# Exact-redo tail: 96 redo columns instead of 128, part of the weight products moved to GpSimd, and the fallback flag computed earlier

A Trainium2 kernel in raw Bass, reviewed for correctness before it was run.

## The reference

~~~python
import numpy as np
import jax
import jax.numpy as jnp
def _softmax(x, axis=-1):
    return jax.nn.softmax(x, axis=axis)
def _gelu(x):
    return jax.nn.gelu(x, approximate=True)
def _silu(x):
    return jax.nn.silu(x)
def _sigmoid(x):
    return jax.nn.sigmoid(x)
def _layernorm(x, axis=-1, eps=1e-05):
    m = jnp.mean(x, axis=axis, keepdims=True)
    v = jnp.var(x, axis=axis, keepdims=True)
    return (x - m) / jnp.sqrt(v + eps)
def _scatter_add(tgt, idx, src, axis=0):
    return tgt.at[idx].add(src)
def _segment_sum(src, seg, n):
    return jax.ops.segment_sum(src, seg, n)
kernel_name = 'mk_adj_resnorm_d2_adj_r2_647af6'
def setup_inputs(seed: int=0):
    np.random.seed(seed)
    _w = jnp.asarray
    def _rec_inputs():
        import jax
        import jax.numpy as jnp
        _gk = jax.random.key(seed)
        x = -0.000929 + 1 * jax.random.normal(jax.random.fold_in(_gk, 1), (4096, 128), jnp.float32)
        _a = jax.random.bernoulli(jax.random.fold_in(_gk, 2), 0.00390625, (4096, 4096))
        adj = _a.astype(jnp.int32)
        return (x, adj)
    x, adj = _rec_inputs()
    def _L0_gnn_setup():
        import jax, jax.numpy as jnp
        import numpy as np
        from jax import lax
        N = 4096
        D = 128
        CHUNK = 128
        key = jax.random.key(seed)
        k1, k2 = jax.random.split(key)
        x = jax.random.normal(k1, (N, D), dtype=jnp.float32)
        adj = jax.random.randint(k2, (N, N), 0, 2, dtype=jnp.int32)
        return {'x': x, 'adj': adj}
    _L0_gnn_all = _L0_gnn_setup()
    _L0_gnn_in = {k: v for k, v in _L0_gnn_all.items() if k in ()}
    del _L0_gnn_all
    def _L1_gnn_setup():
        import jax, jax.numpy as jnp
        import numpy as np
        N = 4096
        IN = 128
        OUT = 128
        THR = 0.0001
        ALPHA = 0.2
        NEG = -1000000000.0
        key = jax.random.key(seed)
        k1, k2, k3, k4 = jax.random.split(key, 4)
        inp = jax.random.normal(k1, (N, IN), jnp.float32)
        W = jax.random.normal(k2, (IN, OUT), jnp.float32) * (1.414 * np.sqrt(2.0 / (IN + OUT)))
        a = jax.random.normal(k3, (2 * OUT, 1), jnp.float32) * (1.414 * np.sqrt(2.0 / (2 * OUT + 1)))
        adj = jax.random.randint(k4, (N, N), 0, 2, jnp.int32)
        return {'input': inp, 'W': W, 'a': a, 'adj': adj, 'M': N}
    _L1_gnn_all = _L1_gnn_setup()
    _L1_gnn_in = {k: v for k, v in _L1_gnn_all.items() if k in ('W', 'a')}
    del _L1_gnn_all
    return {'x': x, 'adj': adj, 'L1_gnn_W': _L1_gnn_in['W'], 'L1_gnn_a': _L1_gnn_in['a']}
def reference(x, adj, L1_gnn_W, L1_gnn_a):
    import jax
    import jax.numpy as jnp
    def _L0_gnn_ref(x, adj):
        import jax, jax.numpy as jnp
        import numpy as np
        from jax import lax
        N = 4096
        D = 128
        CHUNK = 128
        n, d = x.shape
        neg = jnp.finfo(x.dtype).min
        adj_chunks = adj.reshape(n // CHUNK, CHUNK, n)
        def step(carry, a):
            mask = a != 0
            masked = jnp.where(mask[:, :, None], x[None, :, :], neg)
            m = jnp.max(masked, axis=1)
            has_nbr = jnp.any(mask, axis=1)
            out = jnp.where(has_nbr[:, None], m, jnp.zeros((), x.dtype))
            return (carry, out)
        _, out = lax.scan(step, None, adj_chunks)
        return out.reshape(n, d)
    def _L1_gnn_ref(input, W, a, adj, M):
        import jax, jax.numpy as jnp
        import numpy as np
        N = 4096
        IN = 128
        OUT = 128
        THR = 0.0001
        ALPHA = 0.2
        NEG = -1000000000.0
        h = input @ W
        a_src = a[:OUT, 0]
        a_dst = a[OUT:, 0]
        e = jax.nn.leaky_relu((h[:M] @ a_src)[:, None] + (h @ a_dst)[None, :], negative_slope=ALPHA)
        valid = (adj[:M] > 0) & (h.sum(axis=1) != 0)[None, :]
        att = jax.nn.softmax(jnp.where(valid, e, NEG), axis=1)
        att = jnp.where(valid, att, 0.0)
        L = valid.sum(axis=1).astype(h.dtype)
        top = att.max(axis=1)
        attention = jnp.where(att >= THR, att, 0.0) * L[:, None]
        attention = jnp.where((top > THR)[:, None], attention, 0.0)
        h_prime = attention @ h
        return jax.nn.elu(h[:M] + h_prime)
    x = _layernorm(x + _L0_gnn_ref(x, adj), axis=-1)
    x = _layernorm(x + _L1_gnn_ref(x, L1_gnn_W, L1_gnn_a, adj, 4096), axis=-1)
    return x
_drawn_inputs = setup_inputs
def setup_inputs(seed=0):
    import zlib
    import numpy as np
    out = dict(_drawn_inputs(seed))
    spreads = {}
    factors = {}
    for name, (base, spread) in spreads.items():
        noise = np.random.default_rng([zlib.crc32(name.encode()), seed]).standard_normal(out[name].shape)
        drawn = base * np.exp(spread * noise) if base else spread * noise
        out[name] = jnp.asarray(drawn.astype(out[name].dtype))
    for name, factor in factors.items():
        out[name] = (out[name] * factor).astype(out[name].dtype)
    return out
~~~

## The kernel before

This version passed the check below.

Parts that the change does not touch are left out, as marked.

~~~python
from contextlib import ExitStack
import concourse.bass as bass
import concourse.mybir as mybir
ALU = mybir.AluOpType
ACT = mybir.ActivationFunctionType
AX = mybir.AxisListType
F32, BF16, I32, U32 = mybir.dt.float32, mybir.dt.bfloat16, mybir.dt.int32, mybir.dt.uint32
FP8 = mybir.dt.float8e4
P = 128
N = 4096
D = 128
TILES = N // P
GT = 4
GROUPS = TILES // GT
ROWS = GT * P
SEG = 128
SEGS = N // SEG
PAIRS = SEGS // 2
NONE = SEG - 1
QUARTERS = 4
QUARTER = SEGS // QUARTERS
QPAIRS = QUARTER // 2
PARTS = [(0, 6), (6, 12), (12, 18), (18, 24), (24, 28), (28, 32)]
PART = 6
NPARTS = len(PARTS)
BEGUN = 3
ORDER = ([(g, k) for g in range(BEGUN) for k in range(4)] + [(g, k) for k in (4, 5) for g in range(BEGUN)]
         + [(g, k) for g in range(BEGUN, GROUPS) for k in range(NPARTS)])
AT = {part: i for i, part in enumerate(ORDER)}
SEGS_DONE = [sum(PARTS[k][1] - PARTS[k][0] for g, k in ORDER[:i + 1]) for i in range(len(ORDER))]
ENDS = [17, 20, 24, 27, 31, 37, 43, 49]
STEPS_AFTER = 7
RING, WEIGHTS_AHEAD = 5, 4
BATCHES = [(0, 20), (20, 24), (24, 28), (28, 32)]
SHIFT_SEGS = BATCHES[0][1]
BLOCK = 15
BLOCKS = 10
COUNT, REST, PICKS = BLOCKS, BLOCKS + 1, BLOCKS + 2
CODES = BLOCKS + 3
CODE_UNIT = 512.0
EXPONENT = 0x7F800000
TOPK = 16
LEVELS = 3
LIST = 24
DIRECT = 5
EXTRA = 10
SLOTS = DIRECT + EXTRA
ABSENT = -(2.0 ** 64)
HCOLS = D + 5
ZCOL, TCOL, DCOL, VCOL, SCOL = D, D + 1, D + 2, D + 3, D + 4
HPAD = HCOLS + 1
GATE_COL, LEAST_COL, ROW_COL = ZCOL, TCOL, HCOLS
EPS, THR, ALPHA, NEG = 1e-5, 1e-4, 0.2, -1e9
MARGIN = 1.01
STEEP = 3.0
T_SHIFT = 40.0
D_RANGE, S_RANGE = 24.0, 24.0
SHIFT_SLACK = 8.0
CHUNK = 32
CHUNKS = N // CHUNK
DENSE_MAX_STEPS = 6
DENSE_ATTEND_STEPS = 20
CHUNK_STEPS = 2
LATE = [("turns", 2, (2, 3)), ("heads", 4, (3,)), ("route", 13, (1, 2)), ("index", 14, (1, 2))]
WEIGHTS = [("turned_weights", 5), ("weight_sums", 7)]
EARLY = [("shift", 7, 0), ("spread", 10, 0), ("spread", 12, 1)]
TAIL = [("turns", 8), ("heads", 8), ("route", 8), ("index", 8), ("spread", 2), ("turns", 9), ("heads", 9), ("route", 9),
# ... lines 68 to 83 left out
FILL = {use: i for i, use in enumerate(fills())}
TAIL_START = len(FILL) - len(TAIL)
class Steps:
    def __init__(self, eng, sem, per, turn):
        self.eng, self.sem, self.per, self.base, self.k = eng, sem, per, turn * per, 0
    def __call__(self, instruction, passed=None):
        self.k += 1
        instruction.then_inc(self.sem, 1)
        self.eng.wait_ge(self.sem, self.base + self.k)
        if passed is not None:
            self.eng.sem_inc(passed, 1)
# ... lines 95 to 105 left out
def build(nc, x, adj, W, a, out, adjT, x1_all, h_all, d_all, v_all):
    with ExitStack() as ctx:
        def sb(name, shape, dt=F32):
            return ctx.enter_context(nc.sbuf_tensor(name, shape, dt))
        def ps(name, shape):
            return ctx.enter_context(nc.psum_tensor(name, shape, F32))
        def sem(name):
            return ctx.enter_context(nc.semaphore(name))
# ... lines 114 to 167 left out
        C = sb("C", [P, GT, P])
        CT = sb("CT", [P, ROWS])
        G = sb("G", [P, 32, D])
# ... lines 171 to 225 left out
        e4 = G[:, 4:8, :]
        p4 = G[:, 8:12, :]
        y4 = G[:, 12:16, :]
        x1in = G[:, 16:24, :].rearrange("p (b t) d -> p b t d", b=2)
        out4 = G[:, 24:32, :].rearrange("p (b t) d -> p b t d", b=2)
        ex_adj = adj_flat[:, N + N // 2:2 * N].bitcast(BF16)
        ex_one = adj_flat[:, 0:N].rearrange("p (s e) -> p s e", e=P)
        ex_rise = x_flat[:, 0:N].rearrange("p (s e) -> p s e", e=P)
        ex_rho = rho2[:, 0, 0:P]
        ex_inv = rho2[:, 0, P:2 * P]
        ex_x1 = gmax[:, 0, :]
        info = gmax[:, :, :].rearrange("p t d -> p (t d)")[:, D:D + HPAD]
        ex_out = gmax[:, 3, :]
        d_adj = adj_flat[:, 0:N].bitcast(I32)
        d_p = adj_flat[:, N:2 * N]
        d_bias, d_rows, d_z = at_flat[:, 0:N], at_flat[:, 0:N], at_flat[:, N:2 * N]
# ... lines 242 to 333 left out
        ex_loaded = [sem(f"ex_loaded{c}") for c in range(QUARTERS)]
        ex_rows = sem("ex_rows")
        ex_diag_ready = sem("ex_diag_ready")
        ex_spread = sem("ex_spread")
        ex_rho_ready = sem("ex_rho_ready")
        ex_scaled = sem("ex_scaled")
        ex_step = sem("ex_step")
        ex_cols_ready = sem("ex_cols_ready")
        ex_turned = sem("ex_turned")
        ex_w_ready = sem("ex_w_ready")
        ex_summed = sem("ex_summed")
        ex_u_ready = sem("ex_u_ready")
        neg_ready = sem("neg_ready")
# ... lines 347 to 415 left out
        def _(sp):
# ... lines 417 to 448 left out
            def load_at(i):
                g, k = ORDER[i]
                s0, s1 = PARTS[k]
                if i < RING:
                    for q in range(i * PART // QUARTER, min(((i + 1) * PART - 1) // QUARTER, QUARTERS - 1) + 1):
                        sp.wait_ge(coded, (GROUPS - 1) * QUARTERS + q + 1)
                        sp.wait_ge(at_stored[q], 16 * GROUPS)
                else:
# ... lines 457 to 508 left out
                    sp.dma_start(d_x, x1_t[t]).then_inc(e_tile_loaded, 16)
                    sp.dma_start(h_own, h_t[t]).then_inc(e_tile_loaded, 16)
                    sp.wait_ge(e_y_ready, t + 1)
                    sp.dma_start(out_t[t], d_x1).then_inc(e_out_stored, 16)
                    sp.wait_ge(e_out_stored, 16 * (t + 1))
                    sp.sem_inc(sp_passed, 1)
            sp.wait_ge(ex_stored, 16)
            sp.wait_ge(flag_ready, 1)
            with sp.If(sp.value_load(flag_int[0:1, 0:1], min_val=0, max_val=1) > 0):
                dense()
        @block.gpsimd
        def _(pool):
            def load_adj(g, k):
                if g >= GROUPS:
                    return
# ... lines 524 to 529 left out
            pool.iota(before[:, :], [[-1, P]], base=0, channel_multiplier=1,
                      allow_small_or_imprecise_dtypes=True).then_inc(consts_pool, 1)
            pool.iota(part_id[:, :], [[0, 1]], base=0, channel_multiplier=1,
                      allow_small_or_imprecise_dtypes=True).then_inc(consts_pool, 1)
            pool.iota(code_val[:, :], [[-BLOCK, BLOCKS - 1]], base=0, channel_multiplier=1,
                      allow_small_or_imprecise_dtypes=True).then_inc(consts_pool, 1)
            pool.iota(block_id[:, :], [[1, BLOCKS]], base=0, channel_multiplier=0,
                      allow_small_or_imprecise_dtypes=True).then_inc(consts_pool, 1)
            pool.iota(seg16[:, :, :], [[16, SEGS], [0, BLOCKS]], base=0, channel_multiplier=0,
                      allow_small_or_imprecise_dtypes=True).then_inc(consts_pool, 1)
            pool.iota(place_iota[:, :], [[1, P]], base=1 - P, channel_multiplier=0,
                      allow_small_or_imprecise_dtypes=True).then_inc(consts_pool, 1)
            pool.iota(row_id[:, :], [[P, TILES]], base=0, channel_multiplier=1,
                      allow_small_or_imprecise_dtypes=True).then_inc(consts_pool, 1)
            pool.wait_ge(adj_first, 16)
            pool.dma_start(adj_in[:, 0, :, half:2 * half], adj_g[0][:, :, half:2 * half]).then_inc(adj_loaded[0], 16)
# ... lines 546 to 587 left out
            for c in range(QUARTERS):
                pool.indirect_dma_start(
                    out=ex_adj[:, c * QUARTER * SEG:(c + 1) * QUARTER * SEG], out_offset=None,
                    in_=adj_q, in_offset=bass.IndirectOffsetOnAxis(ap=exact_idx[:, c:c + 1], axis=0)).then_inc(ex_loaded[c], 16)
            pool.wait_ge(ex_listed, 2)
            pool.wait_ge(x1_stored, 16 * GROUPS)
            pool.indirect_dma_start(
                out=ex_x1, out_offset=None, in_=x1_all,
                in_offset=bass.IndirectOffsetOnAxis(ap=exact_idx[:, QUARTERS:QUARTERS + 1], axis=0)).then_inc(ex_rows, 16)
            pool.wait_ge(ex_out_ready, 1)
            pool.wait_ge(out_stored[0], 16 * (GROUPS // 2))
            pool.wait_ge(out_stored[1], 16 * (GROUPS // 2))
            pool.indirect_dma_start(
                out=out, out_offset=bass.IndirectOffsetOnAxis(ap=exact_idx[:, QUARTERS + 1:QUARTERS + 2], axis=0),
                in_=ex_out, in_offset=None, bounds_check=N - 1, oob_is_err=False).then_inc(ex_stored, 16)
            pool.wait_ge(ex_stored, 16)
        @block.scalar
        def _(act):
            def copy_turned_weights():
                b = wait_fill(act, ("turned_weights", 0, 0))
                nc.scalar.copy(wT[:, :], psS[:, b, 0:P]).then_inc(free[b], 1)
            def copy_weight_sums():
                b = wait_fill(act, ("weight_sums", 0, 0))
                nc.scalar.copy(w_aug[:, DCOL:HCOLS], psS[:, b, 0:3]).then_inc(free[b], 1)
            def split(k, i):
                s0, s1 = k * QUARTER, (k + 1) * QUARTER
                if i == 1:
                    act.wait_ge(split_rest, k + 1)
                if i == 2:
                    act.wait_ge(split_rest2, k + 1)
                nc.scalar.copy(x_split[:, i, s0:s1, :], xs[:, s0:s1, :]).then_inc((split_high, split_mid, split_low)[i], 1)
            def evict(p):
                if p >= GROUPS * PAIRS:
# ... lines 621 to 623 left out
                if g and u % QPAIRS == 0:
                    act.wait_ge(coded, (g - 1) * QUARTERS + u // QPAIRS + 1)
                    act.wait_ge(at_stored[u // QPAIRS], 16 * g)
                nc.scalar.copy(at[:, 2 * u:2 * u + 2, :], turn_home, saturate=True).then_inc(at_ready, 1)
            def heat(g, s):
                n = g * SEGS + s
                act.wait_ge(ranked, n + 1)
                if n >= 4:
                    act.wait_ge(hot_used, n - 3)
                nc.scalar.activation(hot[:, n % 4, :], psR[:, n % 2, :], ACT.Relu, bias=is_none[:, :]).then_inc(hot_ready, 1)
            def copy_codes(q):
                g, k = q // QUARTERS, q % QUARTERS
# ... lines 636 to 638 left out
                nc.scalar.copy(codes_of[g % 2][:, :, k * QUARTER:(k + 1) * QUARTER, :].rearrange("p t s c -> p t (s c)"),
                               psC[:, 0:GT * QUARTER * CODES].rearrange("p (t c) -> p t c", t=GT)).then_inc(codes_copied, 1)
            def copy_turns(g):
                b = wait_fill(act, ("turns", g, 0))
# ... lines 643 to 665 left out
            def scales(n):
# ... lines 667 to 672 left out
                nc.scalar.activation(h_f[:, s0:s1, TCOL], h_seg[:, s0:s1, DCOL], ACT.Exp, bias=cols[:, 2:3],
                                     scale=ALPHA - STEEP).then_inc(cols_ready, 1)
            def spread_rho(g):
                if g < BEGUN:
                    b = wait_fill(act, ("spread", g, 0))
                    from_ps, done = regions(("spread", g, 0))[0], free[b]
                else:
                    act.wait_ge(s_spread, g - BEGUN + 1)
                    act.wait_ge(relu_ready, SEGS_DONE[AT[g - 3, NPARTS - 1]])
                    from_ps, done = psS[:, 0, 0:ROWS], rho_ready
                nc.scalar.activation(rho[g % 3], from_ps, ACT.Exp, bias=cols[:, 3:4], scale=1.0 - ALPHA).then_inc(done, 1)
            def relu_part(i):
                g, k = ORDER[i]
# ... lines 686 to 700 left out
                for s in range(s0, s1):
                    nc.scalar.activation(home[:, s - s0, :], rho[g % 3], ACT.Relu, bias=minus1[:, :],
                                         scale=r_col[:, s:s + 1]).then_inc(relu_ready, 1)
            for g in range(GROUPS):
                for u in range(PAIRS):
# ... lines 706 to 732 left out
            def logs(g):
                act.wait_ge(zt_ready, g + 1)
                nc.scalar.activation(lnzt[:, :, :], zt[:, :, :], ACT.Ln, bias=zero1[:, :]).then_inc(lnzt_ready, 1)
            def uexp(g):
                act.wait_ge(neg_ready, g + 1)
                nc.scalar.activation(e4, e4, ACT.Exp, bias=zero1[:, :]).then_inc(uexp_ready, 1)
            def deviation1(g):
                act.wait_ge(var1_ready, g + 1)
                nc.scalar.sqrt(std[:, :], mv[:, :, 1]).then_inc(std1_ready, 1)
            for i in range(len(ORDER) + STEPS_AFTER):
# ... lines 743 to 764 left out
                for g in range(GROUPS):
                    if g >= BEGUN and i == AT[g, 0] - 3:
                        spread_rho(g)
                    if i == ENDS[g] + 1:
                        logs(g)
                        uexp(g)
                    if i == ENDS[g] + 2:
                        deviation1(g)
            act.wait_ge(ex_spread, 1)
            nc.scalar.copy(ex_inv, psS[:, 0, 0:P])
            nc.scalar.activation(ex_rho, psS[:, 0, P:2 * P], ACT.Exp, bias=cols[:, 3:4], scale=1.0 - ALPHA
                                 ).then_inc(ex_rho_ready, 1)
            act.wait_ge(ex_cols_ready, 1)
            act.wait_ge(ex_scaled, 1)
            for c in range(1, QUARTERS):
                for s in range(c * QUARTER, (c + 1) * QUARTER):
                    nc.scalar.mul(ex_one[:, s, :], ex_inv, h_f[:, s, ZCOL:ZCOL + 1])
                    last = nc.scalar.mul(ex_rise[:, s, :], ex_rho, rf_col[:, s:s + 1])
                last.then_inc(ex_rho_ready, 1)
            act.wait_ge(ex_neg_ready, 1)
            nc.scalar.activation(e4[:, 0, :], e4[:, 0, :], ACT.Exp, bias=zero1[:, :]).then_inc(ex_uexp_ready, 1)
            act.wait_ge(ex_var_ready, 1)
            nc.scalar.sqrt(std[:, 0:1], mv[:, 0, 1:2]).then_inc(ex_std_ready, 1)
            def dense():
                with act.Fori(0, TILES) as t:
                    act.wait_ge(d_var_ready, t + 1)
                    nc.scalar.sqrt(d_std, d_mv[:, 1:2]).then_inc(d_std_ready, 1)
                    act.wait_ge(d_x1_turned, t + 1)
                    nc.scalar.copy(d_x1T, psT[:, 0, 0:P]).then_inc(d_x1T_copied, 1)
                    act.wait_ge(d_h_ready, t + 1)
                    nc.scalar.copy(d_hh, psR[:, 0, 0:D])
                    nc.scalar.copy(s_all[:, bass.ds(t, 1)], psR[:, 0, SCOL:SCOL + 1])
                    nc.scalar.copy(d_h[:, 0:1], psR[:, 0, DCOL:DCOL + 1])
                    nc.scalar.activation(sgn, psR[:, 0, VCOL:VCOL + 1], ACT.Sign).then_inc(act_step, 1)
                    act.wait_ge(act_step, t + 1)
                    nc.scalar.square(d_h[:, 1:2], sgn).then_inc(d_h_saved, 1)
                with act.Fori(0, TILES) as t:
                    act.wait_ge(e_logits_ready, t + 1)
                    nc.scalar.activation(d_p, d_z, ACT.Exp, bias=nmx, accum_out=zs).then_inc(e_exp_ready, 1)
                    for c in range(TILES):
                        act.wait_ge(e_turned, TILES * t + c + 1)
                        nc.scalar.copy(d_wT[c % 2], psT[:, 0, 0:P]).then_inc(e_turn_copied, 1)
                    act.wait_ge(e_neg_ready, t + 1)
                    nc.scalar.activation(d_uexp, d_uneg, ACT.Exp).then_inc(e_uexp_ready, 1)
                    act.wait_ge(e_var_ready, t + 1)
                    nc.scalar.sqrt(d_std, d_mv[:, 1:2]).then_inc(e_std_ready, 1)
            act.wait_ge(ex_stored, 16)
            act.wait_ge(flag_ready, 1)
            with act.If(act.value_load(flag_int[0:1, 0:1], min_val=0, max_val=1) > 0):
                dense()
        @block.tensor
        def _(pe):
            def turn(p):
                if p >= GROUPS * PAIRS:
                    return
# ... lines 820 to 1003 left out
            def weigh(i):
# ... lines 1005 to 1007 left out
                if k == 0:
# ... lines 1009 to 1013 left out
                    elif g == 2:
                        pe.wait_ge(codes_copied, GROUPS * QUARTERS)
                        pe.wait_ge(at_ready, GROUPS * PAIRS)
                    else:
# ... lines 1018 to 1080 left out
                        count_suspects(g)
                    if i == ENDS[g] + 4:
                        list_suspects(g)
            pe.wait_ge(ex_diag_ready, 1)
            nc.tensor.matmul(psS[:, 0, 0:2 * P], ones[:, :], spread3[:, 0:2, :].rearrange("p k c -> p (k c)"),
                             start=True, stop=True).then_inc(ex_spread, 1)
            pe.wait_ge(u_ready, GROUPS)
            def ex_turn(c):
                pe.wait_ge(ex_loaded[c], 16)
                for s in range(QUARTER):
                    mm = nc.tensor.transpose(ex_turn_home[c][:, s, :], ex_adj[:, (c * QUARTER + s) * SEG:
                                                                            (c * QUARTER + s + 1) * SEG], ident_bf[:, :])
                mm.then_inc(ex_turned, 1)
            def ex_weigh(c):
                pe.wait_ge(ex_w_ready, c + 1)
                for s in range(c * QUARTER, (c + 1) * QUARTER):
                    mm = nc.tensor.matmul(psR[:, 0, 0:D], ex_rise[:, s, :], h_seg[:, s, 0:D], start=(s == 0),
                                          stop=(s == SEGS - 1))
                if c == QUARTERS - 1:
                    mm.then_inc(ex_summed, 1)
            ex_turn(0)
            ex_turn(1)
            ex_weigh(0)
            ex_turn(2)
            ex_weigh(1)
            ex_turn(3)
            ex_weigh(2)
            ex_weigh(3)
            pe.wait_ge(flag_ready_cols, 1)
            nc.tensor.matmul(psC[:, 0:4], ones[:, :], flag_cols[:, :], start=True, stop=True).then_inc(flag_spread, 1)
            def dense():
                with pe.Fori(0, TILES) as t:
                    pe.wait_ge(d_x1_ready, t + 1)
                    nc.tensor.transpose(psT[:, 0, 0:P], d_x1, ident[:, :]).then_inc(d_x1_turned, 1)
                    pe.wait_ge(d_x1T_copied, t + 1)
                    nc.tensor.matmul(psR[:, 0, 0:HCOLS], d_x1T, w_aug[:, :], start=True, stop=True
# ... lines 1117 to 1119 left out
                with pe.Fori(0, TILES) as t:
                    pe.wait_ge(e_weights_ready, t + 1)
                    for c in range(TILES):
                        pe.wait_ge(e_turn_copied, TILES * t + c + 1)
                        nc.tensor.transpose(psT[:, 0, 0:P], d_p[:, c * P:(c + 1) * P], ident[:, :]
                                            ).then_inc(e_turned, 1)
                        pe.wait_ge(e_turn_copied, TILES * t + c + 2)
                        mm = nc.tensor.matmul(psR[:, 0, 0:D], d_wT[c % 2], h_rows[:, c, :],
                                              start=(c == 0), stop=(c == TILES - 1))
                    mm.then_inc(e_sum_ready, 1)
            pe.wait_ge(ex_stored, 16)
            pe.wait_ge(flag_ready, 1)
            with pe.If(pe.value_load(flag_int[0:1, 0:1], min_val=0, max_val=1) > 0):
                dense()
        @block.vector
        def _(dve):
            V = nc.vector
            own_t = Tally(dve, dve_step)
            mark, after = own_t.mark, own_t.after
            V.memset(xs[96:P, 0:QUARTER, :], ABSENT).then_inc(x_blank, 1)
            V.memset(ones[:, :], 1.0).then_inc(consts_dve, 1)
            V.memset(two_ones[:, :], 1.0).then_inc(consts_dve, 1)
            V.memset(a3[:, 1:2], 1.0).then_inc(consts_dve, 1)
# ... lines 1143 to 1151 left out
            dve.wait_ge(consts_pool, 7)
            V.tensor_scalar(ident[:, :], before[:, :], 0.0, None, ALU.is_equal).then_inc(consts_dve, 1)
            V.tensor_scalar(is_none[:, :], part_id[:, :], float(NONE), None, ALU.is_equal)
            V.tensor_scalar(is_row[:, 0:1], part_id[:, :], 0.0, None, ALU.is_equal)
            V.tensor_scalar(is_row[:, 1:2], part_id[:, :], 1.0, None, ALU.is_equal)
            V.tensor_scalar(is_source[:, :], part_id[:, :], float(NONE), None, ALU.is_lt).then_inc(consts_dve, 1)
            dve.wait_ge(consts_dve, 5)
            V.tensor_scalar(before[:, :], before[:, :], 0.0, None, ALU.is_lt).then_inc(consts_dve, 1)
            dve.wait_ge(consts_dve, 6)
            V.tensor_copy(ident_bf[:, :], ident[:, :])
# ... lines 1162 to 1200 left out
            def best(g, u):
                b = wait_fill(dve, ("select", g, u))
                if u == 0:
                    if g:
                        after(merge_mark[0])
                    V.tensor_copy(acc_flat, psS[:, b, :]).then_inc(free[b], 1)
                else:
                    dve.wait_ge(free[last_max[0][0]], last_max[0][1])
                    V.tensor_tensor(acc_flat, acc_flat, psS[:, b, :], ALU.max).then_inc(free[b], 1)
                last_max[0] = (b, FILL["select", g, u] // 2 + 1)
            def join(g):
# ... lines 1212 to 1217 left out
            def count(g):
                dve.wait_ge(codes_copied, (g + 1) * QUARTERS)
                tiles = slice(g * GT, (g + 1) * GT)
                V.tensor_reduce(deg[:, tiles], codes_of[g % 2][:, :, :, COUNT], AX.X, ALU.add)
# ... lines 1222 to 1416 left out
            for g in range(GROUPS):
                for u in range(PAIRS):
# ... lines 1419 to 1450 left out
                    if g == GROUPS - 1:
                        if u == 5:
                            V.tensor_copy(ws_rep[:, :], w_aug[:, SCOL:SCOL + 1].to_broadcast([P, P])).then_inc(w_aug_ready, 1)
                        if u == 6:
                            wait_taken(dve, "heads", GROUPS - 1)
# ... lines 1456 to 1471 left out
            def take_sums(g):
# ... lines 1473 to 1489 left out
                dve.wait_ge(u_ready, g + 1)
                V.tensor_scalar(e4, u4, 0.0, None, ALU.min).then_inc(neg_ready, 1)
                V.tensor_scalar(p4, u4, 0.0, None, ALU.max).then_inc(dve_step, 1)
                own_t.n += 1
# ... lines 1494 to 1507 left out
            def elu_norm(g):
# ... lines 1509 to 1521 left out
                V.tensor_scalar(mv[:, :, 1], mv[:, :, 1], EPS, None, ALU.add).then_inc(var1_ready, 1)
            def finish(g):
                dve.wait_ge(std1_ready, g + 1)
                a = mark(V.reciprocal(rstd[:, :], std[:, :]))
# ... lines 1526 to 1532 left out
            def place_suspects(g):
# ... lines 1534 to 1543 left out
                V.tensor_tensor(C[:, :, :], place_iota[:, :].unsqueeze(1).to_broadcast([P, GT, P]),
                                sus_at[:, :].unsqueeze(2).to_broadcast([P, GT, P]), ALU.is_equal
                                ).then_inc(suspects_placed, 1)
                V.tensor_tensor(base[:, 0:1], base[:, 0:1], psS[:, 1, GT:GT + 1], ALU.add).then_inc(suspects_taken, 1)
            def take_list(g):
                dve.wait_ge(suspects_listed, g + 1)
                if g:
                    V.tensor_tensor(info, info, psS[:, 1, 8:8 + HPAD], ALU.add).then_inc(suspects_taken, 1)
                else:
                    V.tensor_copy(info, psS[:, 1, 8:8 + HPAD]).then_inc(suspects_taken, 1)
            for i in range(len(ORDER) + STEPS_AFTER):
                if i < len(ORDER):
                    mask_part(i)
                if i == 0:
                    normalise(GROUPS - 3)
                    count(GROUPS - 1)
                    make_lists(GROUPS - 2, 2)
                    scale_part(2)
                    top_keys(GROUPS - 1, 0)
                    top_keys(GROUPS - 1, 1)
# ... lines 1564 to 1631 left out
            V.tensor_scalar(exact_idx[:, 0:QUARTERS], place_iota[:, P - QUARTERS:P], exact_at[:, 0:1],
                            float(QUARTERS * N + QUARTERS - 1), ALU.add, ALU.add).then_inc(ex_listed, 1)
            after(c)
            V.tensor_scalar(exact_idx[:, QUARTERS:QUARTERS + 1], exact_at[:, 1:2], float(N), None, ALU.add
                            ).then_inc(ex_listed, 1)
            after(b)
            a = mark(V.reciprocal(exact_at[:, 2:3], ex_least[:, :]))
            after(a)
            V.tensor_scalar(spread3[:, 0, :], ident[:, :], exact_at[:, 2:3], None, ALU.mult).then_inc(ex_diag_ready, 1)
            finish(GROUPS - 1)
            dve.wait_ge(ex_rho_ready, 1)
            a = mark(V.tensor_tensor(ex_rho, ex_rho, ex_inv, ALU.mult))
            after(a)
            dve.sem_inc(ex_scaled, 1)
            ex = Tally(dve, ex_step)
            def of_sources(cols_of, c):
                return cols_of[:, c * QUARTER:(c + 1) * QUARTER].unsqueeze(2).to_broadcast([P, QUARTER, P])
            def of_rows(row):
                return row.unsqueeze(1).to_broadcast([P, QUARTER, P])
            def quarter(home, c):
                return home[:, c * QUARTER:(c + 1) * QUARTER, :]
            def ex_products():
                ex.mark(V.tensor_tensor(quarter(ex_rise, 0), of_rows(ex_rho), of_sources(rf_col[:, :], 0), ALU.mult))
                ex.mark(V.tensor_tensor(quarter(ex_one, 0), of_rows(ex_inv), of_sources(h_f[:, :, ZCOL], 0), ALU.mult))
            def ex_weights(c):
                if c:
                    dve.wait_ge(ex_rho_ready, c + 1)
                else:
                    ex.after(ex.n)
                a = ex.mark(V.tensor_tensor(quarter(ex_rise, c), quarter(ex_rise, c), quarter(ex_one, c), ALU.max))
                ex.after(a)
                ex.mark(V.scalar_tensor_tensor(out=quarter(ex_one, c), in0=quarter(ex_rise, c), scalar=1.0,
                                               in1=quarter(ex_rise, c), op0=ALU.is_ge, op1=ALU.mult))
            def ex_mask(c, done):
                dve.wait_ge(ex_turned, c + 1)
                ex.after(done)
                V.tensor_tensor(quarter(ex_rise, c), quarter(ex_one, c), ex_turn_home[c], ALU.mult).then_inc(ex_w_ready, 1)
            ex_products()
            ex_weights(0)
            done = [ex.n]
            ex_weights(1)
            done.append(ex.n)
            ex_mask(0, done[0])
            ex_weights(2)
            done.append(ex.n)
            ex_mask(1, done[1])
            ex_weights(3)
            done.append(ex.n)
            ex_mask(2, done[2])
            ex_mask(3, done[3])
            a = ex.mark(V.tensor_tensor(exact_at[:, 3:4], ex_least[:, :], info[:, GATE_COL:GATE_COL + 1], ALU.mult))
            dve.wait_ge(ex_rows, 16)
            dve.wait_ge(ex_summed, 1)
            ex.after(a)
            V.scalar_tensor_tensor(out=u4[:, 0, :], in0=psR[:, 0, 0:D], scalar=exact_at[:, 3:4], in1=info[:, 0:D],
                                   op0=ALU.mult, op1=ALU.add).then_inc(ex_u_ready, 1)
            dve.wait_ge(ex_u_ready, 1)
            V.tensor_scalar(e4[:, 0, :], u4[:, 0, :], 0.0, None, ALU.min).then_inc(ex_neg_ready, 1)
            a = ex.mark(V.tensor_scalar(p4[:, 0, :], u4[:, 0, :], 0.0, None, ALU.max))
            dve.wait_ge(ex_uexp_ready, 1)
# ... lines 1692 to 1701 left out
            V.tensor_scalar(mv[:, 0, 1:2], mv[:, 0, 1:2], EPS, None, ALU.add).then_inc(ex_var_ready, 1)
            dve.wait_ge(ex_std_ready, 1)
            a = ex.mark(V.reciprocal(rstd[:, 0:1], std[:, 0:1]))
            ex.after(a)
            V.tensor_scalar(ex_out, y4[:, 0, :], mv[:, 0, 0:1], rstd[:, 0:1], ALU.subtract, ALU.mult
                            ).then_inc(ex_out_ready, 1)
            def check(i, *args, **kw):
                return mark(V.tensor_scalar(chk[:, i:i + 1], *args, **kw))
            V.tensor_reduce(chk[:, 2:3], pick_count[:, :], AX.X, ALU.add)
            V.tensor_reduce(chk[:, 3:4], list_sums[:, :, 0], AX.X, ALU.add)
            V.tensor_reduce(chk[:, 4:5], list_sums[:, :, 1], AX.X, ALU.add)
            V.tensor_reduce(chk[:, 10:11], rest_count[:, :], AX.X, ALU.add)
            V.tensor_reduce(chk[:, 5:6], over_sums[:, :], AX.X, ALU.add)
            V.tensor_reduce(chk[:, 7:8], deg[:, :], AX.X, ALU.min)
            V.tensor_scalar(junk[:, :, :].rearrange("p t c -> p (t c)")[:, 0:SEGS], h_seg[:, :, VCOL], 0.0, 0.0,
                            ALU.is_equal, ALU.add, accum_out=chk[:, 8:9])
            a = mark(V.tensor_scalar(chk[:, 0:1], chk[:, 0:1], D_RANGE, None, ALU.is_gt))
            V.tensor_scalar(chk[:, 1:2], chk[:, 1:2], S_RANGE, None, ALU.is_gt)
            V.tensor_scalar(chk[:, 11:12], chk[:, 11:12], SHIFT_SLACK, None, ALU.is_gt)
            a = mark(V.tensor_scalar(chk[:, 9:10], base[:, 0:1], float(P), None, ALU.is_gt))
            after(a)
            a = mark(V.tensor_scalar(chk[:, 7:8], chk[:, 7:8], 0.5, None, ALU.is_lt))
            after(a)
            V.tensor_tensor(flag_cols[:, 0:1], chk[:, 3:4], chk[:, 10:11], ALU.subtract)
            V.tensor_scalar(flag_cols[:, 1:2], chk[:, 2:3], float(TILES * SEGS), None, ALU.add)
            V.tensor_tensor(chk[:, 4:5], chk[:, 4:5], chk[:, 5:6], ALU.add)
            V.tensor_tensor(chk[:, 7:8], chk[:, 7:8], chk[:, 8:9], ALU.add)
            V.tensor_tensor(chk[:, 9:10], chk[:, 9:10], chk[:, 11:12], ALU.add)
            a = mark(V.tensor_tensor(chk[:, 0:1], chk[:, 0:1], chk[:, 1:2], ALU.add))
            after(a)
            V.tensor_tensor(flag_cols[:, 2:3], chk[:, 4:5], chk[:, 7:8], ALU.add)
            V.tensor_tensor(flag_cols[:, 3:4], chk[:, 0:1], chk[:, 9:10], ALU.add).then_inc(flag_ready_cols, 1)
            dve.wait_ge(flag_spread, 1)
            V.tensor_scalar(flag[:, :], psC[:, 0:4], 0.0, None, ALU.not_equal).then_inc(flag_checked, 1)
            dve.wait_ge(flag_checked, 1)
            V.reduce_max(flag1[:, :], flag[:, :], axis=AX.X).then_inc(flag_checked, 1)
            dve.wait_ge(flag_checked, 2)
            V.tensor_copy(flag_int[:, :], flag1[:, :]).then_inc(flag_ready, 1)
            def dense_max(t):
                step = Steps(dve, d_max_step, DENSE_MAX_STEPS, t)
                dve.wait_ge(d_tile_loaded, 32 * (t + 1))
                V.tensor_scalar(d_bias, d_adj, 0.0, ABSENT, ALU.is_equal, ALU.mult)
                V.memset(d_acc, ABSENT)
                step(V.tensor_scalar(d_sum, d_adj, 0.0, 0.0, ALU.not_equal, ALU.add, accum_out=cnt))
                step(V.tensor_scalar(d_has, cnt, 1.0, None, ALU.min), dve_passed)
                with dve.Fori(0, CHUNKS // 2) as c:
                    for b in range(2):
# ... lines 1749 to 1752 left out
                        V.tensor_tensor(summed_, d_chunks[b].rearrange("p (j d) -> p j d", d=D),
                                        d_bias[:, bass.ds((c * 2 + b) * CHUNK, CHUNK)].unsqueeze(2)
                                        .to_broadcast([P, CHUNK, D]), ALU.add).then_inc(d_chunk_used, 1)
                        dve.wait_ge(d_chunk_used, chunk + 3)
                        link(V.tensor_reduce(d_max, d_sum.rearrange("p (j d) -> p d j", d=D), AX.X, ALU.max))
# ... lines 1758 to 1764 left out
                step(V.reciprocal(d_rstd, d_std))
                V.tensor_scalar(d_x1, d_y0, d_mv[:, 0:1], d_rstd, ALU.subtract, ALU.mult).then_inc(d_x1_ready, 1)
                step.end()
            def dense_attend(t):
# ... lines 1769 to 1788 left out
                step(V.tensor_tensor(d_u, d_hsum, h_own, ALU.add))
                V.tensor_scalar(d_uneg, d_u, 0.0, None, ALU.min).then_inc(e_neg_ready, 1)
                step(V.tensor_scalar(d_upos, d_u, 0.0, None, ALU.max))
                dve.wait_ge(e_uexp_ready, t + 1)
# ... lines 1793 to 1798 left out
                step(V.reciprocal(d_rstd, d_std))
                V.tensor_scalar(d_x1, d_y0, d_mv[:, 0:1], d_rstd, ALU.subtract, ALU.mult).then_inc(e_y_ready, 1)
                step.end()
            def dense():
                dve.sem_inc(d_chunk_used, 2)
                with dve.Fori(0, TILES) as t:
                    dense_max(t)
                dve.wait_ge(d_rows_loaded, 48)
                with dve.Fori(0, TILES) as t:
                    dense_attend(t)
            dve.wait_ge(ex_stored, 16)
            dve.wait_ge(flag_ready, 1)
            with dve.If(dve.value_load(flag_int[0:1, 0:1], min_val=0, max_val=1) > 0):
                dense()
_INS = ['x', 'adj', 'L1_gnn_W', 'L1_gnn_a']
def kernel(**inputs):
    import numpy as _np
    import concourse.bacc as _bacc
    from concourse import mybir as _mybir
# ... lines 1818 to 1820 left out
    for name in _INS:
        a = _np.ascontiguousarray(inputs[name])
        arrays[f"in_{name}_dram"] = a
        args.append(nc.dram_tensor(f"in_{name}_dram", a.shape, _mybir.dt.from_np(a.dtype), kind="ExternalInput").ap())
    args.append(nc.dram_tensor("out_0_dram", (N, D), _mybir.dt.float32, kind="ExternalOutput").ap())
    args.append(nc.dram_tensor("adjT_dram", (GROUPS, P, SEGS, ROWS), _mybir.dt.float8e4, kind="Internal").ap())
    for name, cols in ("x1_dram", D), ("h_dram", D), ("d_dram", 1), ("v_dram", 1):
        args.append(nc.dram_tensor(name, (N, cols), _mybir.dt.float32, kind="Internal").ap())
# ... lines 1829 to 1832 left out
~~~

## The change

The tail recomputes a short list of suspect rows exactly and then decides whether the dense fallback must run. This version caps the list at `REDO = 96`, so each redo tensor has 96 columns, and it gives two of the four `ex_one` quarters to GpSimd to relieve ScalarE. The flag's partial sums move into the main loop, its cross-partition sum is issued before the redo transposes, and every engine that branches on the flag loads it before waiting for the last store. The last group's square root and normalisation move behind the redo products, to shorten the critical path.

~~~diff
--- before.py
+++ after.py
@@ -55,8 +55,9 @@
 STEEP = 3.0
 T_SHIFT = 40.0
 D_RANGE, S_RANGE = 24.0, 24.0
 SHIFT_SLACK = 8.0
+REDO = 96
 CHUNK = 32
 CHUNKS = N // CHUNK
 DENSE_MAX_STEPS = 6
 DENSE_ATTEND_STEPS = 20
@@ -228,12 +229,12 @@
         y4 = G[:, 12:16, :]
         x1in = G[:, 16:24, :].rearrange("p (b t) d -> p b t d", b=2)
         out4 = G[:, 24:32, :].rearrange("p (b t) d -> p b t d", b=2)
         ex_adj = adj_flat[:, N + N // 2:2 * N].bitcast(BF16)
-        ex_one = adj_flat[:, 0:N].rearrange("p (s e) -> p s e", e=P)
-        ex_rise = x_flat[:, 0:N].rearrange("p (s e) -> p s e", e=P)
-        ex_rho = rho2[:, 0, 0:P]
-        ex_inv = rho2[:, 0, P:2 * P]
+        ex_one = adj_flat[:, 0:SEGS * REDO].rearrange("p (s e) -> p s e", e=REDO)
+        ex_rise = x_flat[:, 0:SEGS * REDO].rearrange("p (s e) -> p s e", e=REDO)
+        ex_rho = rho2[:, 0, 0:REDO]
+        ex_inv = rho2[:, 0, P:P + REDO]
         ex_x1 = gmax[:, 0, :]
         info = gmax[:, :, :].rearrange("p t d -> p (t d)")[:, D:D + HPAD]
         ex_out = gmax[:, 3, :]
         d_adj = adj_flat[:, 0:N].bitcast(I32)
@@ -336,8 +337,9 @@
         ex_diag_ready = sem("ex_diag_ready")
         ex_spread = sem("ex_spread")
         ex_rho_ready = sem("ex_rho_ready")
         ex_scaled = sem("ex_scaled")
+        ex_one_ready = sem("ex_one_ready")
         ex_step = sem("ex_step")
         ex_cols_ready = sem("ex_cols_ready")
         ex_turned = sem("ex_turned")
         ex_w_ready = sem("ex_w_ready")
@@ -511,11 +513,12 @@
                     sp.wait_ge(e_y_ready, t + 1)
                     sp.dma_start(out_t[t], d_x1).then_inc(e_out_stored, 16)
                     sp.wait_ge(e_out_stored, 16 * (t + 1))
                     sp.sem_inc(sp_passed, 1)
+            sp.wait_ge(flag_ready, 1)
+            flagged = sp.value_load(flag_int[0:1, 0:1], min_val=0, max_val=1)
             sp.wait_ge(ex_stored, 16)
-            sp.wait_ge(flag_ready, 1)
-            with sp.If(sp.value_load(flag_int[0:1, 0:1], min_val=0, max_val=1) > 0):
+            with sp.If(flagged > 0):
                 dense()
         @block.gpsimd
         def _(pool):
             def load_adj(g, k):
@@ -593,8 +596,15 @@
             pool.wait_ge(x1_stored, 16 * GROUPS)
             pool.indirect_dma_start(
                 out=ex_x1, out_offset=None, in_=x1_all,
                 in_offset=bass.IndirectOffsetOnAxis(ap=exact_idx[:, QUARTERS:QUARTERS + 1], axis=0)).then_inc(ex_rows, 16)
+            pool.wait_ge(ex_rho_ready, 1)
+            pool.wait_ge(ex_cols_ready, 1)
+            for c in range(2, QUARTERS):
+                segs = slice(c * QUARTER, (c + 1) * QUARTER)
+                nc.gpsimd.tensor_tensor(ex_one[:, segs, :], ex_inv.unsqueeze(1).to_broadcast([P, QUARTER, REDO]),
+                                        h_f[:, segs, ZCOL].unsqueeze(2).to_broadcast([P, QUARTER, REDO]), ALU.mult
+                                        ).then_inc(ex_one_ready, 1)
             pool.wait_ge(ex_out_ready, 1)
             pool.wait_ge(out_stored[0], 16 * (GROUPS // 2))
             pool.wait_ge(out_stored[1], 16 * (GROUPS // 2))
             pool.indirect_dma_start(
@@ -767,21 +777,23 @@
                         spread_rho(g)
                     if i == ENDS[g] + 1:
                         logs(g)
                         uexp(g)
-                    if i == ENDS[g] + 2:
+                    if i == ENDS[g] + 2 and g < GROUPS - 1:
                         deviation1(g)
             act.wait_ge(ex_spread, 1)
-            nc.scalar.copy(ex_inv, psS[:, 0, 0:P])
-            nc.scalar.activation(ex_rho, psS[:, 0, P:2 * P], ACT.Exp, bias=cols[:, 3:4], scale=1.0 - ALPHA
+            nc.scalar.copy(ex_inv, psS[:, 0, 0:REDO])
+            nc.scalar.activation(ex_rho, psS[:, 0, P:P + REDO], ACT.Exp, bias=cols[:, 3:4], scale=1.0 - ALPHA
                                  ).then_inc(ex_rho_ready, 1)
             act.wait_ge(ex_cols_ready, 1)
             act.wait_ge(ex_scaled, 1)
             for c in range(1, QUARTERS):
                 for s in range(c * QUARTER, (c + 1) * QUARTER):
-                    nc.scalar.mul(ex_one[:, s, :], ex_inv, h_f[:, s, ZCOL:ZCOL + 1])
+                    if c == 1:
+                        nc.scalar.mul(ex_one[:, s, :], ex_inv, h_f[:, s, ZCOL:ZCOL + 1])
                     last = nc.scalar.mul(ex_rise[:, s, :], ex_rho, rf_col[:, s:s + 1])
                 last.then_inc(ex_rho_ready, 1)
+            deviation1(GROUPS - 1)
             act.wait_ge(ex_neg_ready, 1)
             nc.scalar.activation(e4[:, 0, :], e4[:, 0, :], ACT.Exp, bias=zero1[:, :]).then_inc(ex_uexp_ready, 1)
             act.wait_ge(ex_var_ready, 1)
             nc.scalar.sqrt(std[:, 0:1], mv[:, 0, 1:2]).then_inc(ex_std_ready, 1)
@@ -807,11 +819,12 @@
                     act.wait_ge(e_neg_ready, t + 1)
                     nc.scalar.activation(d_uexp, d_uneg, ACT.Exp).then_inc(e_uexp_ready, 1)
                     act.wait_ge(e_var_ready, t + 1)
                     nc.scalar.sqrt(d_std, d_mv[:, 1:2]).then_inc(e_std_ready, 1)
+            act.wait_ge(flag_ready, 1)
+            flagged = act.value_load(flag_int[0:1, 0:1], min_val=0, max_val=1)
             act.wait_ge(ex_stored, 16)
-            act.wait_ge(flag_ready, 1)
-            with act.If(act.value_load(flag_int[0:1, 0:1], min_val=0, max_val=1) > 0):
+            with act.If(flagged > 0):
                 dense()
         @block.tensor
         def _(pe):
             def turn(p):
@@ -1083,8 +1096,10 @@
                         list_suspects(g)
             pe.wait_ge(ex_diag_ready, 1)
             nc.tensor.matmul(psS[:, 0, 0:2 * P], ones[:, :], spread3[:, 0:2, :].rearrange("p k c -> p (k c)"),
                              start=True, stop=True).then_inc(ex_spread, 1)
+            pe.wait_ge(flag_ready_cols, 1)
+            nc.tensor.matmul(psS[:, 1, 0:4], ones[:, :], flag_cols[:, :], start=True, stop=True).then_inc(flag_spread, 1)
             pe.wait_ge(u_ready, GROUPS)
             def ex_turn(c):
                 pe.wait_ge(ex_loaded[c], 16)
                 for s in range(QUARTER):
@@ -1093,9 +1108,9 @@
                 mm.then_inc(ex_turned, 1)
             def ex_weigh(c):
                 pe.wait_ge(ex_w_ready, c + 1)
                 for s in range(c * QUARTER, (c + 1) * QUARTER):
-                    mm = nc.tensor.matmul(psR[:, 0, 0:D], ex_rise[:, s, :], h_seg[:, s, 0:D], start=(s == 0),
+                    mm = nc.tensor.matmul(psR[0:REDO, 0, 0:D], ex_rise[:, s, :], h_seg[:, s, 0:D], start=(s == 0),
                                           stop=(s == SEGS - 1))
                 if c == QUARTERS - 1:
                     mm.then_inc(ex_summed, 1)
             ex_turn(0)
@@ -1105,10 +1120,8 @@
             ex_weigh(1)
             ex_turn(3)
             ex_weigh(2)
             ex_weigh(3)
-            pe.wait_ge(flag_ready_cols, 1)
-            nc.tensor.matmul(psC[:, 0:4], ones[:, :], flag_cols[:, :], start=True, stop=True).then_inc(flag_spread, 1)
             def dense():
                 with pe.Fori(0, TILES) as t:
                     pe.wait_ge(d_x1_ready, t + 1)
                     nc.tensor.transpose(psT[:, 0, 0:P], d_x1, ident[:, :]).then_inc(d_x1_turned, 1)
@@ -1126,11 +1139,12 @@
                         pe.wait_ge(e_turn_copied, TILES * t + c + 2)
                         mm = nc.tensor.matmul(psR[:, 0, 0:D], d_wT[c % 2], h_rows[:, c, :],
                                               start=(c == 0), stop=(c == TILES - 1))
                     mm.then_inc(e_sum_ready, 1)
+            pe.wait_ge(flag_ready, 1)
+            flagged = pe.value_load(flag_int[0:1, 0:1], min_val=0, max_val=1)
             pe.wait_ge(ex_stored, 16)
-            pe.wait_ge(flag_ready, 1)
-            with pe.If(pe.value_load(flag_int[0:1, 0:1], min_val=0, max_val=1) > 0):
+            with pe.If(flagged > 0):
                 dense()
         @block.vector
         def _(dve):
             V = nc.vector
@@ -1550,11 +1564,48 @@
                 if g:
                     V.tensor_tensor(info, info, psS[:, 1, 8:8 + HPAD], ALU.add).then_inc(suspects_taken, 1)
                 else:
                     V.tensor_copy(info, psS[:, 1, 8:8 + HPAD]).then_inc(suspects_taken, 1)
+            def flag_parts():
+                def check(i, *args, **kw):
+                    return mark(V.tensor_scalar(chk[:, i:i + 1], *args, **kw))
+                V.tensor_reduce(chk[:, 2:3], pick_count[:, :], AX.X, ALU.add)
+                V.tensor_reduce(chk[:, 3:4], list_sums[:, :, 0], AX.X, ALU.add)
+                V.tensor_reduce(chk[:, 4:5], list_sums[:, :, 1], AX.X, ALU.add)
+                V.tensor_reduce(chk[:, 10:11], rest_count[:, :], AX.X, ALU.add)
+                V.tensor_reduce(chk[:, 5:6], over_sums[:, :], AX.X, ALU.add)
+                V.tensor_reduce(chk[:, 7:8], deg[:, :], AX.X, ALU.min)
+                V.tensor_scalar(junk[:, :, :].rearrange("p t c -> p (t c)")[:, 0:SEGS], h_seg[:, :, VCOL], 0.0, 0.0,
+                                ALU.is_equal, ALU.add, accum_out=chk[:, 8:9])
+                check(0, chk[:, 0:1], D_RANGE, None, ALU.is_gt)
+                check(1, chk[:, 1:2], S_RANGE, None, ALU.is_gt)
+                a = check(11, chk[:, 11:12], SHIFT_SLACK, None, ALU.is_gt)
+                after(a)
+                a = check(7, chk[:, 7:8], 0.5, None, ALU.is_lt)
+                after(a)
+                V.tensor_tensor(flag_cols[:, 0:1], chk[:, 3:4], chk[:, 10:11], ALU.subtract)
+                V.tensor_scalar(flag_cols[:, 1:2], chk[:, 2:3], float(TILES * SEGS), None, ALU.add)
+                V.tensor_tensor(chk[:, 4:5], chk[:, 4:5], chk[:, 5:6], ALU.add)
+                V.tensor_tensor(chk[:, 7:8], chk[:, 7:8], chk[:, 8:9], ALU.add)
+                a = mark(V.tensor_tensor(chk[:, 0:1], chk[:, 0:1], chk[:, 1:2], ALU.add))
+                after(a)
+                V.tensor_tensor(flag_cols[:, 2:3], chk[:, 4:5], chk[:, 7:8], ALU.add)
+                mark(V.tensor_tensor(chk[:, 0:1], chk[:, 0:1], chk[:, 11:12], ALU.add))
+            def flag_sums():
+                V.scalar_tensor_tensor(out=flag_cols[:, 3:4], in0=base[:, 0:1], scalar=float(REDO), in1=chk[:, 0:1],
+                                       op0=ALU.is_gt, op1=ALU.add).then_inc(flag_ready_cols, 1)
+            def find_flag():
+                dve.wait_ge(flag_spread, 1)
+                V.tensor_scalar(flag[:, :], psS[:, 1, 0:4], 0.0, None, ALU.not_equal).then_inc(flag_checked, 1)
+                dve.wait_ge(flag_checked, 1)
+                V.reduce_max(flag1[:, :], flag[:, :], axis=AX.X).then_inc(flag_checked, 1)
+                dve.wait_ge(flag_checked, 2)
+                V.tensor_copy(flag_int[:, :], flag1[:, :]).then_inc(flag_ready, 1)
             for i in range(len(ORDER) + STEPS_AFTER):
                 if i < len(ORDER):
                     mask_part(i)
+                if i == 36:
+                    flag_parts()
                 if i == 0:
                     normalise(GROUPS - 3)
                     count(GROUPS - 1)
                     make_lists(GROUPS - 2, 2)
@@ -1637,24 +1688,26 @@
             after(b)
             a = mark(V.reciprocal(exact_at[:, 2:3], ex_least[:, :]))
             after(a)
             V.tensor_scalar(spread3[:, 0, :], ident[:, :], exact_at[:, 2:3], None, ALU.mult).then_inc(ex_diag_ready, 1)
-            finish(GROUPS - 1)
+            flag_sums()
             dve.wait_ge(ex_rho_ready, 1)
             a = mark(V.tensor_tensor(ex_rho, ex_rho, ex_inv, ALU.mult))
             after(a)
             dve.sem_inc(ex_scaled, 1)
             ex = Tally(dve, ex_step)
             def of_sources(cols_of, c):
-                return cols_of[:, c * QUARTER:(c + 1) * QUARTER].unsqueeze(2).to_broadcast([P, QUARTER, P])
+                return cols_of[:, c * QUARTER:(c + 1) * QUARTER].unsqueeze(2).to_broadcast([P, QUARTER, REDO])
             def of_rows(row):
-                return row.unsqueeze(1).to_broadcast([P, QUARTER, P])
+                return row.unsqueeze(1).to_broadcast([P, QUARTER, REDO])
             def quarter(home, c):
                 return home[:, c * QUARTER:(c + 1) * QUARTER, :]
             def ex_products():
                 ex.mark(V.tensor_tensor(quarter(ex_rise, 0), of_rows(ex_rho), of_sources(rf_col[:, :], 0), ALU.mult))
                 ex.mark(V.tensor_tensor(quarter(ex_one, 0), of_rows(ex_inv), of_sources(h_f[:, :, ZCOL], 0), ALU.mult))
             def ex_weights(c):
+                if c >= 2:
+                    dve.wait_ge(ex_one_ready, c - 1)
                 if c:
                     dve.wait_ge(ex_rho_ready, c + 1)
                 else:
                     ex.after(ex.n)
@@ -1664,9 +1717,9 @@
                                                in1=quarter(ex_rise, c), op0=ALU.is_ge, op1=ALU.mult))
             def ex_mask(c, done):
                 dve.wait_ge(ex_turned, c + 1)
                 ex.after(done)
-                V.tensor_tensor(quarter(ex_rise, c), quarter(ex_one, c), ex_turn_home[c], ALU.mult).then_inc(ex_w_ready, 1)
+                V.tensor_tensor(quarter(ex_rise, c), quarter(ex_one, c), ex_turn_home[c][:, :, 0:REDO], ALU.mult).then_inc(ex_w_ready, 1)
             ex_products()
             ex_weights(0)
             done = [ex.n]
             ex_weights(1)
@@ -1678,8 +1731,10 @@
             ex_weights(3)
             done.append(ex.n)
             ex_mask(2, done[2])
             ex_mask(3, done[3])
+            find_flag()
+            finish(GROUPS - 1)
             a = ex.mark(V.tensor_tensor(exact_at[:, 3:4], ex_least[:, :], info[:, GATE_COL:GATE_COL + 1], ALU.mult))
             dve.wait_ge(ex_rows, 16)
             dve.wait_ge(ex_summed, 1)
             ex.after(a)
@@ -1704,40 +1759,8 @@
             a = ex.mark(V.reciprocal(rstd[:, 0:1], std[:, 0:1]))
             ex.after(a)
             V.tensor_scalar(ex_out, y4[:, 0, :], mv[:, 0, 0:1], rstd[:, 0:1], ALU.subtract, ALU.mult
                             ).then_inc(ex_out_ready, 1)
-            def check(i, *args, **kw):
-                return mark(V.tensor_scalar(chk[:, i:i + 1], *args, **kw))
-            V.tensor_reduce(chk[:, 2:3], pick_count[:, :], AX.X, ALU.add)
-            V.tensor_reduce(chk[:, 3:4], list_sums[:, :, 0], AX.X, ALU.add)
-            V.tensor_reduce(chk[:, 4:5], list_sums[:, :, 1], AX.X, ALU.add)
-            V.tensor_reduce(chk[:, 10:11], rest_count[:, :], AX.X, ALU.add)
-            V.tensor_reduce(chk[:, 5:6], over_sums[:, :], AX.X, ALU.add)
-            V.tensor_reduce(chk[:, 7:8], deg[:, :], AX.X, ALU.min)
-            V.tensor_scalar(junk[:, :, :].rearrange("p t c -> p (t c)")[:, 0:SEGS], h_seg[:, :, VCOL], 0.0, 0.0,
-                            ALU.is_equal, ALU.add, accum_out=chk[:, 8:9])
-            a = mark(V.tensor_scalar(chk[:, 0:1], chk[:, 0:1], D_RANGE, None, ALU.is_gt))
-            V.tensor_scalar(chk[:, 1:2], chk[:, 1:2], S_RANGE, None, ALU.is_gt)
-            V.tensor_scalar(chk[:, 11:12], chk[:, 11:12], SHIFT_SLACK, None, ALU.is_gt)
-            a = mark(V.tensor_scalar(chk[:, 9:10], base[:, 0:1], float(P), None, ALU.is_gt))
-            after(a)
-            a = mark(V.tensor_scalar(chk[:, 7:8], chk[:, 7:8], 0.5, None, ALU.is_lt))
-            after(a)
-            V.tensor_tensor(flag_cols[:, 0:1], chk[:, 3:4], chk[:, 10:11], ALU.subtract)
-            V.tensor_scalar(flag_cols[:, 1:2], chk[:, 2:3], float(TILES * SEGS), None, ALU.add)
-            V.tensor_tensor(chk[:, 4:5], chk[:, 4:5], chk[:, 5:6], ALU.add)
-            V.tensor_tensor(chk[:, 7:8], chk[:, 7:8], chk[:, 8:9], ALU.add)
-            V.tensor_tensor(chk[:, 9:10], chk[:, 9:10], chk[:, 11:12], ALU.add)
-            a = mark(V.tensor_tensor(chk[:, 0:1], chk[:, 0:1], chk[:, 1:2], ALU.add))
-            after(a)
-            V.tensor_tensor(flag_cols[:, 2:3], chk[:, 4:5], chk[:, 7:8], ALU.add)
-            V.tensor_tensor(flag_cols[:, 3:4], chk[:, 0:1], chk[:, 9:10], ALU.add).then_inc(flag_ready_cols, 1)
-            dve.wait_ge(flag_spread, 1)
-            V.tensor_scalar(flag[:, :], psC[:, 0:4], 0.0, None, ALU.not_equal).then_inc(flag_checked, 1)
-            dve.wait_ge(flag_checked, 1)
-            V.reduce_max(flag1[:, :], flag[:, :], axis=AX.X).then_inc(flag_checked, 1)
-            dve.wait_ge(flag_checked, 2)
-            V.tensor_copy(flag_int[:, :], flag1[:, :]).then_inc(flag_ready, 1)
             def dense_max(t):
                 step = Steps(dve, d_max_step, DENSE_MAX_STEPS, t)
                 dve.wait_ge(d_tile_loaded, 32 * (t + 1))
                 V.tensor_scalar(d_bias, d_adj, 0.0, ABSENT, ALU.is_equal, ALU.mult)
@@ -1805,11 +1828,12 @@
                     dense_max(t)
                 dve.wait_ge(d_rows_loaded, 48)
                 with dve.Fori(0, TILES) as t:
                     dense_attend(t)
+            dve.wait_ge(flag_ready, 1)
+            flagged = dve.value_load(flag_int[0:1, 0:1], min_val=0, max_val=1)
             dve.wait_ge(ex_stored, 16)
-            dve.wait_ge(flag_ready, 1)
-            with dve.If(dve.value_load(flag_int[0:1, 0:1], min_val=0, max_val=1) > 0):
+            with dve.If(flagged > 0):
                 dense()
 _INS = ['x', 'adj', 'L1_gnn_W', 'L1_gnn_a']
 def kernel(**inputs):
     import numpy as _np
~~~

## The check

The check is the build for the chip, then a run in the instruction-level simulator with its race detector on. The run must end, and the outputs must be finite and agree with the reference within bounds. The ways it can end:

A. it passes
B. a data race: two accesses to the same memory (SBUF, PSUM or DRAM) that nothing orders, a PSUM bank conflict among them
C. a semaphore race: a wait that different increments can meet, or an increment or clear that is not ordered with a wait and can change what the wait sees
D. deadlock or hang: instructions wait on each other for ever, whether the build finds the cycle, the simulator stops, or the run times out
E. NaN or inf turns up in an output or on the way
F. wrong values: finite, but they differ from the reference by more than the check allows
G. a read of memory that was never written or still holds another tile's data, or an access out of bounds
H. the build refuses the kernel: no space, an operand or instruction that the hardware rules do not allow, or a check of the builder such as low-precision accumulation
I. the chip stops the program with an error

## The review, before the run

**GpSimd writes of `ex_one` (quarters 2 and 3).**
- The target is `adj_flat` columns 1536 to 3071. `ex_adj` starts at column 6144, so the indirect loads do not overlap it.
- GpSimd waits for `ex_rho_ready` 1. That increment follows `ex_spread` on PE, which follows `ex_diag_ready` on DVE. All main-loop weighing on PE, masking on DVE and ScalarE work is therefore over before the region is reused.
- `ex_inv` is written by the ScalarE copy just before the instruction that increments `ex_rho_ready`. `h_f[:, segs, ZCOL]` is covered by `ex_cols_ready`, the same wait that ScalarE uses.
- DVE rescales `ex_rho` at this time but only reads `ex_inv`, so nothing conflicts.
- `ex_one_ready` gets two increments. `dve.wait_ge(ex_one_ready, c - 1)` asks for 1 and 2.
- `ex_rho_ready` still gets 1+3 increments against waits of 1, 2, 3, 4. ScalarE keeps quarter 1 of `ex_one`, issued before the `last` that signals it.
- All operands are in SBUF, as GpSimd requires.

**Flag matmul in `psS[:, 1, 0:4]`.**
- Bank 1 previously held the suspect counts and list. Their last DVE reads precede `flag_sums`, whose completion gives `flag_ready_cols`.
- ScalarE reads only bank 0 at that time, so there is no bank conflict.
- `find_flag` reads the bank late, after `ex_mask(3)`, so no `ex_turn_home` may lie there. The definition is not shown. PE's `u_ready` wait before the transposes suggests these homes are the weighing banks.

**Deadlock.**
- PE now stops at `flag_ready_cols` before `u_ready`. DVE issues `flag_sums` right after `ex_diag_ready` and before waiting for `ex_rho_ready`, so there is no cycle.
- `deviation1(GROUPS - 1)` needs `var1_ready` from the main loop and then the ex loops, which need `ex_scaled`. DVE sends `ex_scaled` before it reaches `finish`.
- `finish(GROUPS - 1)` then releases the last output store. GpSimd waits for that store only before the scatter.
- The count of `std1_ready` is unchanged.

**Buffers of the last group.** `y4` and `mv` stay untouched between `elu_norm` and the later `finish`, and only `deviation1(GROUPS - 1)` writes `std` there. The redo path overwrites them only after `finish` in DVE order, and ScalarE rewrites `std[:, 0:1]` only after `ex_var_ready`.

**96 of 128 partitions.**
- `psR[0:REDO, 0, 0:D]` covers exactly three quadrants, and `start` leaves the fourth alone.
- The following `scalar_tensor_tensor` still reads all 128 partitions. Partitions 96 to 127 hold old, finite values from earlier full-height matmuls, not unwritten memory.
- Empty slots have zero in `info`, so `exact_at[:, 3:4]` is 0 there and `u4` becomes 0. Their scatter index is expected to fall out of range, with `oob_is_err=False`.
- Broadcast shapes agree: `[P, 8, 96]` everywhere, with `ex_turn_home[c][:, :, 0:REDO]`.
- Slicing the first 96 columns needs suspects placed from 0 upwards. `place_iota` running from 1-P to 0 fits a count with P subtracted for suspects, though the formula is hidden.
- More than 96 suspects raises the flag through `base > REDO` and takes the dense path.

**Early flag parts at `i == 36`.**
- `deg`, the lists and the head columns belong to layer 0 and the heads. Source segments 24 to 31 are consumed by steps 12 to 17, so these are final well before 36.
- `chk` 0, 1 and 11 are written in omitted code and must also be final by then.
- Read-after-write chains inside `flag_parts` are closed by `after(a)`. `base` and `chk[:, 0:1]` in `flag_sums` are separated from their writers by later own-engine waits.

**Flag load.** Each engine that branches on the flag waits for `flag_ready` before `value_load` and for `ex_stored` before the branch. Nothing rewrites `flag_int`.

Least trusted: the early `flag_parts`, because the writers of `chk` 0, 1 and 11 are not visible. Next is the full-height read of `psR` after a 96-row write.

A 0.77, B 0.07, C 0.02, D 0.03, E 0.02, F 0.05, G 0.02, H 0.02, I 0.00

Forecast: A.

## The result

The version passed the check. It also gave the right result on a Trainium2 chip.

## Which parts matter

Each of these was run through the same check:

- the change without its part at lines 811 to 1097 (from `act.wait_ge(ex_stored, 16)`) of the kernel before: was refused by the build ("AssertionError: matmul output partition dimension mismatch: expected 96 (lhsT free dimension), but got 128 /   line 1850, in kernel: build(nc, *args) /   line 827, in build: @block.tensor")
- the change without its part at lines 1668 to 1811 (from `V.tensor_tensor(quarter(ex_rise, c), quarter(ex_one, c), ex_turn_home[`) of the kernel before: was refused by the build ("AssertionError: tensor_tensor free size mismatch: AP[0] has 768 elements per partition, AP[2] has 1024 elements per partition /   line 1882, in kernel: build(nc, *args) /   line 1148, in build: @block.vector")

## Why

The version passes, and it gave the right result on a Trainium2 chip. The places below hold by reading unless a run is named.

**The 96-column shape.** Both runs with a part left out stopped in the build. One reported a matmul output of 128 partitions against an expected 96. The other reported 768 elements per partition against 1024, which is 8 × 96 against 8 × 128. They show that `psR[0:REDO, 0, 0:D]` and `ex_turn_home[c][:, :, 0:REDO]` must change together with the `ex_rise` and `ex_one` views. They say nothing about ordering.

**Rows beyond the new cap.** `flag_sums` tests `base[:, 0:1]` against `float(REDO)`. Had the old `float(P)` stayed, a list of 97 to 128 rows would not have raised the flag through this term, although slots 96 to 127 get no fresh sum. Not run.

**Stale partitions.** `scalar_tensor_tensor(out=u4[:, 0, :], in0=psR[:, 0, 0:D], ...)` still reads 128 partitions, while the new group writes 96. The last quadrant keeps older data. `heat` reads `psR[:, n % 2, :]` over all partitions earlier, so this is not never-written memory.

**ScalarE and VectorE around `finish(GROUPS - 1)`.** On VectorE the code order is now `flag_sums()`, then `dve.sem_inc(ex_scaled, 1)`, the redo products, `find_flag()` and `finish(GROUPS - 1)`, which waits for `std1_ready`. On ScalarE, `act.wait_ge(ex_scaled, 1)` comes before `deviation1(GROUPS - 1)`. VectorE therefore gives `ex_scaled` before it needs the square root. Had `finish` stayed above `ex_scaled` while `deviation1` moved, VectorE would wait for ScalarE's square root and ScalarE for VectorE's later increment, for ever. Not run.

**The flag matmul on TensorE.** `pe.wait_ge(flag_ready_cols, 1)` stands directly after the `ex_spread` matmul. VectorE issues `flag_sums()` after `ex_diag_ready` and before `dve.wait_ge(ex_rho_ready, 1)`, so the increment does not depend on anything later on TensorE. Had `flag_sums()` been put after `ex_mask(3)`, TensorE would wait for it before the transposes that `ex_mask` needs. Not run.

**PSUM banks.** The flag sum goes to `psS[:, 1, 0:4]`, while ScalarE may still read `psS[:, 0, ...]` for `ex_inv` and `ex_rho`. Nothing orders the flag matmul after those reads; the different bank keeps them apart. The Trainium skill's page "PSUM — Partial Sum Buffer" says that two engines on one bank and quadrant collide even at disjoint columns, so spare columns of bank 0 would not have been safe. VectorE's earlier reads of bank 1 in `take_list` come before `flag_sums()` in its order.

**GpSimd's two quarters.** Quarters 2 and 3 of `ex_one` are columns 1536 to 3071, clear of `ex_adj` at 6144. `pool.wait_ge(ex_rho_ready, 1)` follows ScalarE's own main loop. Through `ex_spread` and `ex_diag_ready` it also follows TensorE's and VectorE's. GpSimd reads `ex_inv` (columns 128 to 223 of `rho2[:, 0]`), while VectorE rescales only `ex_rho` (0 to 95). Two increments of `ex_one_ready` meet the waits for 1 and 2 in `ex_weights`. Without those waits only ScalarE's `ex_rho_ready` would guard the quarter, and ScalarE no longer writes it.

**What the evidence does not settle.** It does not show how many suspects the inputs gave, whether the dense branch ran, or when the omitted code writes `chk` columns 0, 1 and 11. The passing run is consistent with these being final by `i == 36`. No timing is shown, so the gain is open.

## On a chip

A simulator pass alone leaves open how real PSUM and engine timing behave: the PSUM page describes collisions that return wrong data, and accumulation bits kept per quadrant, for which 96 rows are exactly three quadrants. Here a chip run is reported and was right, but it shows neither the speed nor, as far as anything printed tells, the dense branch.

## The review in hindsight

The review forecast a pass and was right. The deciding step was tracing the moved waits in each engine's order: "DVE sends `ex_scaled` before it reaches `finish`" and "DVE issues `flag_sums` right after `ex_diag_ready` and before waiting for `ex_rho_ready`". These rule out two wait cycles that the change could have made.

It also separated GpSimd's columns from `ex_adj` with numbers and counted `ex_one_ready`. It put its least trust in the early `flag_parts` and in the full-height read of `psR`, two places where the printed code leaves something open.

One step is stronger than its support. "Empty slots have zero in `info`" is stated as fact, though the code that fills the list is not shown. How much rests on it cannot be read from the print: with at most 96 suspects the last 32 slots should be empty, but the code that sets their scatter index is left out too; with more, the flag goes up.

## What to carry to other kernels

When a wait or a producer is moved in one engine's program, list the order of increments and waits on every engine in the chain again and check that no increment stands behind a wait that depends, directly or through other engines, on that same increment. When a width shrinks, look for every threshold that meant the old width as well as every shape: here the build refused two mismatched shapes, but a limit such as `float(REDO)` is only a number. When a new matmul may run beside another engine's PSUM read that nothing orders, order the two or give it another bank whose own other uses are ordered with it, because by the PSUM page disjoint columns of one bank still collide within a quadrant.
